# A change to a kernel

A Trainium2 kernel in Tile. Each change is traced through the code before it is run; then its result is given, and at the end why.

## The inputs

From the reference program:

~~~python
kernel_name = 'mk_pixart_resid_d4_seqx_r8_00f3ef'
~~~

The reference program's inputs, by name, type and shape:

~~~text
x: float32 [16, 64, 128]
cond_1024: float32 [16, 128]
ctx_1024: float32 [16, 64, 128]
mask_BxS_bf0: bool [16, 64]
mask_BxS2_bf0: bool [16, 64]
L0_xcond_W_attn: float32 [64, 256]
L0_xcond_b_attn: float32 [64]
L0_xcond_W_comb: float32 [128, 256]
L0_xcond_b_comb: float32 [128]
L0_xcond_W_ih: float32 [128, 128]
L0_xcond_b_ih: float32 [128]
L0_xcond_W_hh: float32 [128, 128]
L0_xcond_b_hh: float32 [128]
L0_xcond_W_out: float32 [128, 128]
L0_xcond_b_out: float32 [128]
L0_ffn_router_w: float32 [128, 8]
L0_ffn_router_b: float32 [8]
L0_ffn_w1: float32 [8, 128, 512]
L0_ffn_b1: float32 [8, 512]
L0_ffn_gate: float32 [8, 512]
L0_ffn_w2: float32 [8, 512, 128]
L0_ffn_b2: float32 [8, 128]
L0_ffn_sw1: float32 [128, 256]
L0_ffn_sb1: float32 [256]
L0_ffn_sgate: float32 [256]
L0_ffn_sw2: float32 [256, 128]
L0_ffn_sb2: float32 [128]
L0_ffn_shared_weight: float32 []
L0_ffn_ln_g: float32 [128]
L0_ffn_ln_b: float32 [128]
L1_xcond_ln1_w: float32 [128]
L1_xcond_ln1_b: float32 [128]
L1_xcond_ln2_w: float32 [128]
L1_xcond_ln2_b: float32 [128]
L1_xcond_Wq: float32 [1024, 128]
L1_xcond_Wkv: float32 [2048, 128]
L1_xcond_Wo: float32 [128, 1024]
L1_ffn_clip_x: float32 [1]
L1_ffn_clip_down: float32 [1]
L1_ffn_w_gate: float32 [352, 128]
L1_ffn_w_up: float32 [352, 128]
L1_ffn_w_down: float32 [128, 352]
L2_xcond_n1_w: float32 [6, 256, 128]
L2_xcond_n1_b: float32 [6, 256]
L2_xcond_n2_w: float32 [6, 256, 128]
L2_xcond_n2_b: float32 [6, 256]
L2_xcond_n3_w: float32 [6, 256, 128]
L2_xcond_n3_b: float32 [6, 256]
L2_xcond_qkv_w: float32 [6, 384, 128]
L2_xcond_so_w: float32 [6, 128, 128]
L2_xcond_cq_w: float32 [6, 128, 128]
L2_xcond_ck_w: float32 [6, 128, 128]
L2_xcond_cv_w: float32 [6, 128, 128]
L2_xcond_co_w: float32 [6, 128, 128]
L2_xcond_f1_w: float32 [6, 512, 128]
L2_xcond_f1_b: float32 [6, 512]
L2_xcond_f2_w: float32 [6, 128, 512]
L2_xcond_f2_b: float32 [6, 128]
L2_ffn_Wr: float32 [128, 8]
L2_ffn_br: float32 [8]
L2_ffn_W1: float32 [8, 128, 512]
L2_ffn_b1: float32 [8, 512]
L2_ffn_W2: float32 [8, 512, 128]
L2_ffn_b2: float32 [8, 128]
L3_xcond_attn1_wq: float32 [128, 1024]
L3_xcond_attn1_wk: float32 [128, 1024]
L3_xcond_attn1_wv: float32 [128, 1024]
L3_xcond_attn1_wo: float32 [1024, 128]
L3_xcond_attn1_bo: float32 [128]
L3_xcond_attn2_wq: float32 [128, 1024]
L3_xcond_attn2_wk: float32 [128, 1024]
L3_xcond_attn2_wv: float32 [128, 1024]
L3_xcond_attn2_wo: float32 [1024, 128]
L3_xcond_attn2_bo: float32 [128]
L3_xcond_ff_w1: float32 [128, 1024]
L3_xcond_ff_b1: float32 [1024]
L3_xcond_ff_w2: float32 [512, 128]
L3_xcond_ff_b2: float32 [128]
L3_xcond_norm1_w: float32 [128, 256]
L3_xcond_norm1_b: float32 [256]
L3_xcond_norm2_w: float32 [128, 256]
L3_xcond_norm2_b: float32 [256]
L3_xcond_norm3_w: float32 [128, 256]
L3_xcond_norm3_b: float32 [256]
L3_ffn_gate_w: float32 [128, 8]
L3_ffn_w1: float32 [8, 128, 512]
L3_ffn_b1: float32 [8, 512]
L3_ffn_w2: float32 [8, 512, 128]
L3_ffn_b2: float32 [8, 128]
~~~

## The kernel

This version passes the check below. Parts that the changes do not touch are left out, as marked.

~~~python
import math
import random
from contextlib import ExitStack
import numpy as np
import concourse.bass as bass
from concourse import mybir, bass_isa
F32 = mybir.dt.float32
I32 = mybir.dt.int32
U8 = mybir.dt.uint8
AF = mybir.ActivationFunctionType
ALU = mybir.AluOpType
AX = mybir.AxisListType
PSUM = bass.MemoryType.PSUM
B, T, D = 16, 64, 128
# ... lines 15 to 19 left out
EPS = 1e-5
# ... lines 21 to 24 left out
    at, n = {}, 0
    for name, a in parts:
        at[name] = (n, n + a.shape[1])
# ... lines 28 to 54 left out
    scan = np.ones((128, 1024))
# ... lines 56 to 58 left out
    parts = [
        ("ident", np.eye(128)),
        ("tri", (p[:, None] <= p[None, :]) & (half == half.T)),
        ("half16", half == (np.arange(16) % 2)[None, :]),
        ("par", half == ((np.arange(16) // 8) % 2)[None, :]),
        ("par2", half == np.arange(2)[None, :]),
# ... lines 65 to 71 left out
    packed, at = _pack([(n, np.asarray(a, np.float32)) for n, a in parts])
# ... lines 73 to 75 left out
    arrays, at = {}, {}
# ... lines 77 to 179 left out
        self.tc, self.nc, self.ins, self.at = tc, tc.nc, ins, at
        self.const = ctx.enter_context(tc.tile_pool(name="const", bufs=1))
# ... lines 182 to 189 left out
    def load(self, name, tag, parts=1, layout=None, pool=None, bufs=None):
        src = self.ins[name]
        rows, n = src.shape
        kw = {} if bufs is None else {"bufs": bufs}
        t = (pool or self.wts).tile([rows, n], F32, tag=tag, name=f"{name}_sb", **kw)
        step = -(-n // parts)
        for a in range(0, n, step):
            b = min(n, a + step)
            self.nc.sync.dma_start(out=t[:, a:b], in_=src[:, a:b])
        at = self.at.get(layout or name)
        if at is None:
            return t
        return lambda part: t[:, at[part][0]:at[part][1]]
# ... lines 203 to 206 left out
        self.onehot = self.load("onehot", "onehot", pool=self.const)
        self.onehot = self.onehot.rearrange("k (e m) -> k e m", m=128)
# ... lines 209 to 220 left out
    def s(self, shape, tag, bufs=None):
        self.n += 1
        kw = {} if bufs is None else {"bufs": bufs}
        return self.small.tile(shape, F32, tag=tag, name=f"{tag}_{self.n}", **kw)
    def tile(self, pool, shape, tag, bufs=None):
        self.n += 1
        kw = {} if bufs is None else {"bufs": bufs}
        return pool.tile(shape, F32, tag=tag, name=f"{tag}_{self.n}", **kw)
# ... lines 229 to 240 left out
        for _ in range(4):
# ... lines 242 to 248 left out
        st = self.s([128, NT, 6], "ln_st")
        mv = self.s([128, NT, 2], "ln_mv")
# ... lines 251 to 261 left out
    def to_features(self, ps, src, use, tag="pj"):
# ... lines 263 to 267 left out
    def to_tokens(self, ps, src, h, use, tag="pj"):
# ... lines 269 to 279 left out
        scan = self.c("scan")
# ... lines 281 to 325 left out
        for _ in range(2):
# ... lines 327 to 340 left out
        rs = tiny("s_r")
# ... lines 342 to 379 left out
                    t = self.tile(ps, [128, 4, 128], "pj")
# ... lines 381 to 387 left out
                t = self.tile(ps, [128, 512], "pj")
# ... lines 389 to 425 left out
                    t = self.tile(ps, [128, 4, 128], "pj")
# ... lines 427 to 450 left out
            xn = self.tile(pool, [128, NT, D], "xn")
            self.layernorm(x, xn)
            xT = self.tile(pool, [128, NTOK], "xT")
            self.to_features(ps, xn, lambda h, t: self.evac(h, xT[:, h * 512:(h + 1) * 512], t))
            lp = self.tile(ps, [128, 512], "pj")
# ... lines 456 to 484 left out
                t = self.tile(ps, [128, 512], "pj")
# ... lines 486 to 508 left out
                        t = self.tile(ps, [128, 512], "pj")
# ... lines 510 to 519 left out
                        t = self.tile(ps, [128, 512], "pj")
# ... lines 521 to 538 left out
                yn = self.tile(pool, [128, NT, D], "xn")
# ... lines 540 to 547 left out
        nc.scalar.activation(out, v, AF.Exp, scale=-1.0)
# ... lines 549 to 557 left out
        nc.scalar.activation(P, P, AF.Exp, scale=scale)
# ... lines 559 to 572 left out
            kvT = self.tile(pool, [128, B, 2, T], "kvT")
            xn = self.tile(pool, [128, NT, D], "xn", bufs=2)
# ... lines 575 to 587 left out
            xl = self.tile(pool, [128, NT, D], "xn", bufs=2)
# ... lines 589 to 606 left out
                        t = self.tile(ps, [128, 512], "pj")
# ... lines 608 to 611 left out
                    t = self.tile(ps, [128, 512], "pj")
# ... lines 613 to 616 left out
                        t = self.tile(ps, [128, 4, 128], "pj")
# ... lines 618 to 642 left out
        t = self.tile(ps, [128, 512], "pj")
# ... lines 644 to 650 left out
        part = slice(h * 4, (h + 1) * 4)
# ... lines 652 to 693 left out
                t = self.tile(ps, [128, 512], "pj")
# ... lines 695 to 704 left out
            t = self.tile(ps, [128, 512], "pj")
# ... lines 706 to 708 left out
            xn = self.tile(pool, [128, NT, D], "xn")
# ... lines 710 to 714 left out
            xT = self.tile(pool, [128, NTOK], "xT")
# ... lines 716 to 721 left out
                    tg, tu = self.tile(ps, [IQ, 512], "pj"), self.tile(ps, [IQ, 512], "pj")
# ... lines 723 to 736 left out
                t = self.tile(ps, [128, 512], "pj")
# ... lines 738 to 748 left out
        t = self.tile(ps, [128, 512], "pj")
        for k in range(6):
            self.mm(t[:, k * B:(k + 1) * B], w("ada")[:, k * 128:(k + 1) * 128], cond)
        ada = self.s([128, 6, B], "ada")
# ... lines 753 to 760 left out
        xn = self.tile(pool, [128, NT, D], "xn")
        self.layernorm(x, xn)
        xT = self.tile(pool, [128, NTOK], "xT")
# ... lines 764 to 780 left out
            t = self.tile(ps, [128, 512], "pj")
# ... lines 782 to 796 left out
            t = self.tile(ps, [128, 4, 128], "pj")
# ... lines 798 to 844 left out
                O = self.tile(ps, [128, 8, 18], "pj")
# ... lines 846 to 856 left out
                t = self.tile(ps, [128, 512], "pj")
# ... lines 858 to 860 left out
                t = self.tile(ps, [128, 512], "pj")
# ... lines 862 to 866 left out
        x0 = self.x
# ... lines 868 to 899 left out
                        t = self.tile(ps, [128, 512], "pj")
# ... lines 901 to 919 left out
                    t = self.tile(ps, [128, 512], "pj")
# ... lines 921 to 923 left out
                t = self.tile(ps, [128, 4, 128], "pj")
# ... lines 925 to 953 left out
        x0 = self.x
# ... lines 955 to 988 left out
class _Op:
    __slots__ = ("engine", "ns", "emit", "takes", "table", "home", "users", "homes", "tail", "waits", "slot", "k")
class _Plan:
# ... lines 992 to 996 left out
    def op(self, engine, ns, emit, deps=(), takes=None, on=None, peers=(), table=None):
        o = _Op()
        o.engine, o.ns, o.emit, o.takes, o.table = engine, ns, emit, takes, table
        o.home = o if on is None else on.home
        o.k, o.users, o.slot = len(self.ops), [], None
        deps = list({id(d): d for d in deps if d is not None}.values())
        peers = [d for d in peers if d is not None]
        for d in deps:
            d.users.append((o, True))
        for d in peers:
            d.users.append((o, False))
        o.waits = len(deps) + len(peers)
        o.homes = list({id(d.home): d.home for d in [*deps, *peers, o]}.values())
        self.ops.append(o)
        return o
    def hop(self, o, u):
        return self.HOP[o.engine] if u.engine != o.engine else 40
    def order(self, weight):
# ... lines 1015 to 1027 left out
        while can:
            best = None
            for o in can:
                at = max(clock[o.engine], ready[o.k])
                if o.takes is not None:
                    if self.kinds[o.takes][1] and waiting[o.takes][turn[o.takes]] is not o:
# ... lines 1034 to 1049 left out
            end = clock[o.engine] = at + ns
# ... lines 1051 to 1062 left out
    def run(self, tries=1):
        for o in reversed(self.ops):
            o.tail = o.ns + max(
                (u.tail + (self.hop(o, u) if full else -o.ns) for u, full in o.users), default=0)
        best = None
        for seed in range(tries):
            rng = random.Random(seed)
            shift = {}
            out = self.order(lambda o: 1.0 + (rng.random() - 0.5) * 0.02 * min(seed, 1))
            if out is not None and (best is None or out[-1][1] < best[-1][1]):
                best = out
        for _, _, o, s in best:
            if o.takes is not None:
                o.slot = (s, self.kinds[o.takes][0][s])
            o.emit(o.home.slot and o.home.slot[1])
        self.ops = []
        return best
class _Fast(_Net):
    LOW, HIGH = 1e-25, 1e25
    def __init__(self, ctx, tc, ins, at):
        self.tc, self.nc, self.ins, self.at, self.n = tc, tc.nc, ins, at, 0
        nc = self.nc
        self.const = ctx.enter_context(tc.tile_pool(name="const", bufs=1))
        self.wts = ctx.enter_context(tc.tile_pool(name="wts", bufs=1))
        self.xres = ctx.enter_context(tc.tile_pool(name="xres", bufs=2))
        self.small = ctx.enter_context(tc.tile_pool(name="small", bufs=2))
        self.x = self.xres.tile([128, NT, D], F32, tag="x", name="x_in")
        rows = ins["x"].rearrange("(i p) d -> p i d", p=128)
        for h in range(2):
            nc.sync.dma_start(out=self.x[:, h * 4:(h + 1) * 4, :], in_=rows[:, h * 4:(h + 1) * 4, :])
    def load_rest(self):
        nc, src = self.nc, self.ins["consts"]
        at = self.at["consts"]
        c = self.const.tile(list(src.shape), F32, tag="consts", name="consts_sb")
        cut = at["scan"][0]
        self.c = lambda part: c[:, at[part][0]:at[part][1]]
        self.ident = self.c("ident")
        nc.sync.dma_start(out=c[:, :cut], in_=src[:, :cut])
        self.ctx = self.const.tile([128, NT, D], F32, tag="ctx", name="ctx_tok")
        nc.sync.dma_start(out=self.ctx, in_=self.ins["ctx"].rearrange("(i p) d -> p i d", p=128))
        self.w0 = self.load("w0", "w0", parts=2)
        nc.sync.dma_start(out=c[:, cut:], in_=src[:, cut:])
        self.onehot = self.load("onehot", "onehot", pool=self.const)
        self.onehot = self.onehot.rearrange("k (e m) -> k e m", m=128)
        self.minus_half = self.const.tile([128, NT], F32, tag="minus_half", name="minus_half")
        nc.gpsimd.memset(self.minus_half, -0.5)
        self.moew = None
        self.extremes = self.const.tile([128, 2, 8], F32, tag="extremes", name="extremes")
        nc.gpsimd.memset(self.extremes, 1.0)
    def mm4(self, out, lhsT, rhs, start=True, stop=True):
        for k in range(4):
            rows = slice(32 * k, 32 * k + 32)
            self.mm(out[rows, :], lhsT[:, rows], rhs, start, stop)
# ... lines 1116 to 1119 left out
    def out_of_range(self):
        nc, tc = self.nc, self.tc
        with tc.tile_pool(name="check", bufs=1) as pool, tc.tile_pool(name="check_ps", bufs=1, space=PSUM) as ps:
# ... lines 1123 to 1140 left out
    def load(self, name, tag, parts=1, layout=None, pool=None, bufs=None):
        if tag in ("moe", "moe_b2"):
            pool = self.moew
        elif tag == "wd":
            pool = self.wide
        return super().load(name, tag, parts, layout, pool, bufs)
    def norm_half(self, x, h, out):
        nc = self.nc
        st, mv = self.s([128, 4, 6], "lh_st", 4), self.s([128, 4, 2], "lh_mv", 4)
# ... lines 1150 to 1154 left out
        nc.vector.tensor_scalar(v, mv[:, :, 1], EPS, None, ALU.add)
        nc.gpsimd.tensor_tensor(r, v, self.minus_half[:, 0:4], ALU.pow)
        nb = self.s([128, 4], "lh_nb", 4)
        nc.vector.scalar_tensor_tensor(nb, mv[:, :, 0], -1.0, r, ALU.mult, ALU.mult)
        for k in range(4):
# ... lines 1160 to 1162 left out
            else:
                nc.scalar.activation(
                    out[:, k, :], x[:, h * 4 + k, :], AF.Identity, bias=nb[:, k:k + 1], scale=r[:, k:k + 1])
    def exact_zero(self, pool, x, zero):
        nc, todo = self.nc, []
        def later(f):
            return lambda *a: todo.append(lambda: f(*a))
        TT, TS, STT = (later(f) for f in (
            nc.vector.tensor_tensor, nc.vector.tensor_scalar, nc.vector.scalar_tensor_tensor))
        full = lambda tag: self.tile(pool, [128, NT, D], tag)
        tiny = lambda tag: self.tile(pool, [128, NT], tag)
        scan = self.c("scan").rearrange("p (i d) -> p i d", d=D)
        def each(f, *a, halves=4):
            n = NT // halves
            for k in range(halves):
                cut = lambda v: v[:, k * n:(k + 1) * n] if isinstance(v, bass.AP) else v
                f(*(cut(v) for v in a))
        def groups(v, run, t):
            for k in range(4):
                flat = lambda a: a[:, 2 * k:2 * k + 2, :].rearrange("p i d -> p (i d)")
                todo.append(lambda r=flat(run), c=flat(scan), u=flat(v): nc.vector.tensor_tensor_scan(
                    r, c, u, 0.0, ALU.mult, ALU.add))
            g = run.rearrange("p i (g k) -> p i g k", k=32)[:, :, :, 31]
            TT(t, g[:, :, 0], g[:, :, 1], ALU.add)
            TT(t, t, g[:, :, 2], ALU.add)
            TT(t, t, g[:, :, 3], ALU.add)
        a16 = self.tile(pool, [128, NT, 16], "a16")
        TT(a16, x[:, :, 0:16], x[:, :, 16:32], ALU.add)
# ... lines 1191 to 1204 left out
        d, run, sq = full("d"), full("run"), full("e1")
# ... lines 1206 to 1217 left out
        for _ in range(4):
# ... lines 1219 to 1226 left out
        for _ in range(2):
# ... lines 1228 to 1241 left out
        rs = tiny("s_r")
# ... lines 1243 to 1263 left out
    def decoder(self):
# ... lines 1265 to 1267 left out
        with ExitStack() as st:
# ... lines 1269 to 1289 left out
                    t = self.tile(ps, [128, 512], "pj")
# ... lines 1291 to 1293 left out
                    t = self.tile(ps, [128, 512], "pj")
# ... lines 1295 to 1299 left out
                    t = self.tile(ps, [128, 512], "pj")
# ... lines 1301 to 1303 left out
                    t = self.tile(ps, [128, 4, 128], "pj")
# ... lines 1305 to 1308 left out
            with tc.tile_pool(name="d_rs", bufs=2) as rp, tc.tile_pool(name="d_rps", bufs=2, space=PSUM) as ps, \
# ... lines 1310 to 1341 left out
            with tc.tile_pool(name="d_ps2", bufs=2, space=PSUM) as ps:
                t = self.tile(ps, [128, 512], "pj")
# ... lines 1344 to 1347 left out
                    t = self.tile(ps, [128, 4, 128], "pj")
# ... lines 1349 to 1358 left out
                self.watch(6, RR.rearrange("p b t -> p (b t)"))
        self.x = out
    def plan_buffers(self, plan, pool):
# ... lines 1362 to 1368 stand in the diff
        bd = self.load(name + "_bd", "moe_b2")
        w1 = w("w1").rearrange("p (e c f) -> p e c f", e=E, c=4)
        w2 = w("w2").rearrange("p (e c d) -> p e c d", e=E, c=4)
        x0 = self.x
        x = self.new_x()
        with ExitStack() as st:
# ... lines 1375 to 1382 left out
            for kind, n, shape in self.NORM:
                buffers(kind, n, shape)
            tile = lambda shape, tag: self.tile(pool, shape, tag)
            xT, lg, cw = tile([128, NTOK], "xT"), tile([128, NT, E], "lg"), tile([128, NT * E + 1], "cw")
            cwv = cw[:, :NT * E].rearrange("p (i e) -> p i e", e=E)
            bias = w("b1")
            if gated:
                bias = tile([128, 4 * E], "b1g")
# ... lines 1391 to 1418 left out
            t = plan.op("PE", 250, lambda t: nc.tensor.transpose(t[:NT * E + 1, :128], cw, self.ident), [route], "tp")
# ... lines 1420 to 1422 left out
            for h in range(2):
# ... lines 1424 to 1426 left out
                for e in ([E] if shared else []) + list(range(E)):
# ... lines 1428 to 1460 left out
                    if e == 1:
                        t = plan.op("PE", 870, lambda t, h=h: self.mm(t, cT, bd[:, h * 512:(h + 1) * 512]), [cTo], "tp")
                        last = plan.op("DVE", 690, lambda _, t=t, acc=acc: nc.vector.tensor_tensor(
                            acc.rearrange("p k d -> p (k d)"), acc.rearrange("p k d -> p (k d)"), t.slot[1], ALU.add),
                            [t, last])
                if shared:
                    wide = [128, 4, D]
                    row = lambda n: w(n).unsqueeze(1).to_broadcast(wide)
                    base = plan.op("POOL", 1060, lambda _, h=h: nc.gpsimd.tensor_tensor(
                        half(x, h), half(x0, h), row("ln_b"), ALU.add))
                    xa, xb = self.half_norm(acc, last)
                    g = plan.op("DVE", 690, lambda t: nc.vector.tensor_tensor(t, t, row("ln_g"), ALU.mult),
                                [xa, xb], on=xa)
                    plan.op("DVE", 690, lambda _, h=h, g=g: nc.vector.tensor_tensor(
                        half(x, h), half(x, h), g.home.slot[1], ALU.add), [g, base])
# ... lines 1476 to 1478 left out
    def route(self, tile, lg, cw, deps):
        nc, plan = self.nc, self.plan
        four, three = [128, NT, E, E], [128, NT, E]
        mine, other = lg.unsqueeze(3).to_broadcast(four), lg.unsqueeze(2).to_broadcast(four)
        before = self.c("before").rearrange("p (e f) -> p e f", e=E).unsqueeze(1).to_broadcast(four)
        ra, rb, mx, ex = tile(four, "rank_a"), tile(four, "rank_b"), tile([128, NT], "mx"), tile(three, "ex")
        def top(_):
# ... lines 1486 to 1507 left out
    def heads_buffers(self, plan, pool, ps, many):
# ... lines 1509 to 1521 left out
        for kind, k, shape in self.NORM:
            buffers(kind, k, shape)
    def heads_half(self, h, x, wq, wk, wv, wo, inv, q, ks, vs, many, bias, top):
        nc, plan, n = self.nc, self.plan, 8 if many else 4
        kvq = self.kvq
        keys = lambda t: t.slot[1][:, 512:kvq]
        values = lambda t: t.slot[1][:, kvq:].rearrange("p (b j v) -> p b j v", j=2, v=65)
        oT = plan.op("SP", 0, lambda _: None, [q[0]], "oT")
        oTs, S = [], None
        def project(wt, src, cs):
            return lambda t: self.mm(t, wt[:, cs], src())
        def copy(engine, t, out):
            e = nc.scalar.copy if engine == "ACT" else nc.vector.tensor_copy
            return lambda _: e(out(), t.slot[1])
        for c in range(8):
            cs = slice(c * 128, (c + 1) * 128)
            B_ = plan.op("SP", 0, lambda _: None, [], "QKV", peers=[oT])
            t = plan.op("PE", 870, project(wq, q[1], cs), [q[0]], "pj", peers=[B_])
            qk = [plan.op("ACT", 600, copy("ACT", t, lambda B_=B_: B_.slot[1][:, 0:512]), [t], on=B_)]
            for g, (kdep, src) in enumerate(ks):
                t = plan.op("PE", 870, project(wk, src, cs), [kdep], "pj", peers=[B_])
                e = "ACT" if g and c % 2 else "DVE"
                qk.append(plan.op(e, 600, copy(e, t, lambda B_=B_, g=g: keys(B_)[:, g * 512:(g + 1) * 512]), [t], on=B_))
            vd = []
            for g in range(n // 4):
                def value(t, g=g, cs=cs):
                    for k in range(4):
                        self.mm(t[:, k * 128:(k + 1) * 128], vs[g * 4 + k][1](), wv[:, cs])
                t = plan.op("PE", 890, value, [d for d, _ in vs[g * 4:g * 4 + 4]], "pj", peers=[B_])
                e = "ACT" if not g and c % 2 == 0 else "DVE"
                def vcopy(_, t=t, g=g, e=e, B_=B_):
                    f = nc.scalar.copy if e == "ACT" else nc.vector.tensor_copy
                    f(values(B_)[:, g * 4:(g + 1) * 4, :, 0:64],
                      t.slot[1].rearrange("p (b j v) -> p b j v", b=4, j=2))
                vd.append(plan.op(e, 680, vcopy, [t], on=B_))
            if many or c % 2 == 0:
                S = plan.op("SP", 0, lambda _: None, qk, "S")
                Ss = []
            def scores(S, c=c, B_=B_):
                k, qs = keys(B_), B_.slot[1]
                for b in range(8):
                    for j in range(2):
                        r = slice(j * 64, j * 64 + 64)
                        query = qs[r, b * T:(b + 1) * T]
                        if many:
# ... lines 1567 to 1573 left out
            P = plan.op("ACT", 1030, lambda P, S=S: nc.scalar.activation(
                P.rearrange("p (j n) -> p j n", j=2), S.slot[1], AF.Exp, scale=0.125),
                [o for o, _, _ in Ss], "P", table="exp")
            for u, (_, B_, vd) in enumerate(Ss):
# ... lines 1578 to 1596 left out
                def normalise(t, Ov=Ov, iv=iv):
                    for a in range(2):
                        nc.vector.tensor_tensor(
                            t[:, a * 256:(a + 1) * 256].rearrange("p (i j v) -> p i j v", i=2, j=2),
                            Ov()[:, a, :, :, 0:64], iv[:, a].unsqueeze(3).to_broadcast([128, 2, 2, 64]), ALU.mult)
                On = plan.op("DVE", 860, normalise, [r, O], "On")
                t = plan.op("PE", 700, lambda t, On=On: [nc.tensor.transpose(
                    t[:, i * 128:(i + 1) * 128], On.slot[1][:, i * 128:(i + 1) * 128], self.ident)
                    for i in range(4)], [On], "pj", peers=[oT])
                oTs.append(plan.op("ACT", 600, lambda o, t=t, cc=cc: nc.scalar.copy(o[:, cc, :], t.slot[1]), [t], on=oT))
        flat = x.rearrange("p k d -> p (k d)")
        if bias is not None:
            top = plan.op("POOL", 1060, lambda _: nc.gpsimd.tensor_tensor(
# ... lines 1610 to 1613 left out
            def out(t, i=i):
                for c in range(8):
                    self.mm(t[:, i * 128:(i + 1) * 128], oT.slot[1][:, c, i * 128:(i + 1) * 128], wo[:, c, :],
                            c == 0, c == 7)
            ys.append(plan.op("PE", 1750, out, oTs, on=y, peers=[y]))
        return plan.op("DVE", 690, lambda t: nc.vector.tensor_tensor(flat, flat, t, ALU.add), [*ys, top], on=y)
    def perceiver(self):
        nc, tc = self.nc, self.tc
        w = self.load("w1", "w1", parts=4, pool=self.wide)
        x0 = self.x
        x = self.new_x()
        with ExitStack() as st:
# ... lines 1626 to 1629 left out
            kvT = self.tile(pool, [128, B, 2, T], "kvT")
            inv = self.tile(pool, [128, 2, 64], "inv")
            cond = self.w_cond()
            a, b = self.tile(pool, [128, B], "lat_a"), self.tile(pool, [128, B], "lat_b")
# ... lines 1634 to 1639 left out
            deps = []
            for h in range(2):
                bs, part = slice(h * 8, (h + 1) * 8), slice(h * 4, (h + 1) * 4)
# ... lines 1643 to 1652 stand in the diff
                    kvT[:, bs, 1, :], kvT[:, bs, 1, :], b[:, bs].unsqueeze(2).to_broadcast(wide), ALU.add), [l])
                cp = plan.op("POOL", 1060, lambda _, part=part: nc.gpsimd.tensor_copy(x[:, part, :], x0[:, part, :]))
                deps.append((c, l, cp))
            wo = w("wo").rearrange("p (c d) -> p c d", d=D)
            for h in range(2):
                c, l, cp = deps[h]
                kv = lambda b0, n: kvT[:, b0:b0 + n, :, :].rearrange("p b j t -> p (b j t)")
                q = (l, lambda h=h: kvT[:, h * 8:(h + 1) * 8, 1, :])
                ks = [(l, lambda b0=h * 8 + g * 4: kv(b0, 4)) for g in range(2)]
                vs = [(l, lambda b0=h * 8 + k: kv(b0, 1)) for k in range(8)]
                self.heads_half(h, x[:, h * 4:(h + 1) * 4, :], w("wq"), w("wk"), w("wv"), wo, inv[:, h, :],
                                q, ks, vs, True, None, cp)
            with tc.manual_schedule(engines=None):
                plan.run()
            self.watch(1, inv.rearrange("p h n -> p (h n)"))
        self.x = x
    def block(self):
        nc, tc = self.nc, self.tc
        w = self.load("w3", "w3", parts=8, pool=self.wide)
        x0 = self.x
        x = self.new_x()
        with ExitStack() as st:
# ... lines 1675 to 1680 left out
            buffers("G", 2, [128, 4, 512])
            buffers("ada", 1, [128, 6, B])
            inv = self.tile(pool, [128, 2, 2, 64], "inv")
# ... lines 1684 to 1703 stand in the diff
                        h, xh, w(f"q{s}"), w(f"k{s}"), w(f"v{s}"), w(f"o{s}").rearrange("p (c d) -> p c d", d=D),
                        inv[:, s - 1, h, :], (xT, own), [(kdep, kT)],
                        [(kdep, lambda kT=kT, k=k: kT()[:, k * 128:(k + 1) * 128]) for k in range(4)],
                        False, w(f"bor{s}"), tops[h])
            for h in range(2):
                self.glu_half(w, h, x[:, h * 4:(h + 1) * 4, :], x0, ada, tops[h])
            with tc.manual_schedule(engines=None):
                plan.run()
            self.watch(2, inv.rearrange("p s h n -> p (s h n)"))
        self.x = x
    def glu_half(self, w, h, x, x0, ada, top):
        nc, plan = self.nc, self.plan
        f1, f1b, f2 = w("f1"), w("f1b"), w("f2").rearrange("p (c d) -> p c d", c=4)
        xT = self.adaln_half(x, ada, 2, h, top)
        xb = plan.op("POOL", 1060, lambda _: nc.gpsimd.tensor_tensor(
            x, x, w("f2r").unsqueeze(1).to_broadcast([128, 4, D]), ALU.add), [xT])
        xb = plan.op("POOL", 1060, lambda _: nc.gpsimd.tensor_tensor(
            x, x, x0[:, h * 4:(h + 1) * 4, :], ALU.add), [xb])
        G = plan.op("SP", 0, lambda _: None, [xT], "G")
        gs = []
        for c in range(4):
            tg, ta = (plan.op("PE", 870, lambda t, k=k: self.mm(
                t, f1[:, k * 128:(k + 1) * 128], xT.home.slot[1]), [xT], "pj", peers=[G]) for k in (4 + c, c))
# ... lines 1727 to 1736 left out
        flat = x.rearrange("p k d -> p (k d)")
        return plan.op("DVE", 690, lambda _: nc.vector.tensor_tensor(flat, flat, t.slot[1], ALU.add), [t, xb])
    LPARTS = (("l_a", "ada", "adab"), ("l_s", "q", "o"), ("l_q", "cq", "co"), ("l_k", "ck", "cv"), ("l_f", "f1", "f2r"))
    def layers(self):
        nc, tc = self.nc, self.tc
        x0 = self.x
        out = self.new_x()
        with ExitStack() as st:
# ... lines 1745 to 1751 left out
            at = self.at["l"]
            for (kind, a, b), n in zip(self.LPARTS, (2, 1, 1, 2, 1)):
                buffers(kind, n, [128, at[b][1] - at[a][0]], True)
# ... lines 1755 to 1761 stand in the diff
            self.plan, self.inv = plan, self.tile(pool, [128, NL, 2, 2, 64], "inv")
            self.keep = []
            for k, n in (("s", 1), ("c", 2)):
                u8 = pool.tile([128, B], U8, tag="u8" + k, name="u8" + k)
                nc.sync.dma_start(out=u8, in_=self.ins["km_" + k])
                m8 = self.tile(pool, [128, B], "m8" + k)
                nc.vector.tensor_copy(m8, u8)
                nc.vector.tensor_scalar(m8, m8, -1.0, 1.0, ALU.mult, ALU.add)
                pk = self.tile(pool, [128, B, 16], "pk" + k)
                nc.vector.tensor_tensor(
                    pk, self.c("par").unsqueeze(1).to_broadcast([128, B, 16]),
                    m8.unsqueeze(2).to_broadcast([128, B, 16]), ALU.mult)
                self.keep.append(pk)
                for h in range(2):
                    buffers(f"kr{k}{h}", n, [128, 512], True)
                    vs = [self.tile(pool, [128, 8, 8, 18], f"V{k}{h}{v}") for v in range(n)]
                    for V in vs:
# ... lines 1779 to 1788 left out
            cs = [context(h) for h in range(2)]
# ... lines 1790 to 1792 left out
            tops = [None, None]
            for n in range(NL):
                w = self.layer_loads(n)
                kv = [self.keys_values(w, "c", cs[h], lambda h=h: ctxT[:, h * 512:(h + 1) * 512], h) for h in range(2)]
# ... lines 1797 to 1807 left out
    def layer_loads(self, n):
        nc, plan, at, src = self.nc, self.plan, self.at["l"], self.ins[f"l{n}"]
# ... lines 1810 to 1814 left out
        def part(name):
# ... lines 1816 to 1819 left out
        return part
    def layer_adapt(self, w):
        nc, plan, cond = self.nc, self.plan, self.w_cond()
        load, ada = w("ada")
        _, adab = w("adab")
        def project(t):
            for k in range(6):
                self.mm(t[:, k * B:(k + 1) * B], ada()[:, k * 128:(k + 1) * 128], cond)
        a = plan.op("SP", 0, lambda _: None, takes="ada")
        t = plan.op("PE", 1400, project, [load], "pj", peers=[a])
        def shift(a):
            nc.vector.tensor_tensor(
                a, t.slot[1][:, :6 * B].rearrange("p (k b) -> p k b", b=B),
                adab().unsqueeze(2).to_broadcast([128, 6, B]), ALU.add)
# ... lines 1834 to 1840 stand in the diff
                nc.vector.bn_stats(out=t[:, k, :], in_=x[:, k, :])
# ... lines 1842 to 1871 stand in the diff
        m = plan.op("DVE", 690, lambda a: nc.vector.tensor_tensor(
            view(a), view(t.slot[1]), part(2 * n), ALU.mult), [t, ada], "xT")
        return plan.op("POOL", 1060, lambda a: nc.gpsimd.tensor_tensor(
            view(a), view(a), part(2 * n + 1), ALU.add), [m, ada], on=m)
    def rotary_half(self, w, names, src, dep, take, peers=()):
# ... lines 1877 to 1879 left out
        u = plan.op("SP", 0, lambda _: None, [w(names[0])[0], dep], "u", peers=peers)
        us = []
        for k, (name, table) in enumerate(zip(names, ("cos", "sin"))):
            load, wt = w(name)
            t = plan.op("PE", 870, lambda t, wt=wt: self.mm(t, wt(), src()), [load, dep], "pj", peers=[u, *peers])
            us.append(plan.op("DVE", 690, lambda u, t=t, k=k, table=table: nc.vector.tensor_tensor(
                view(u[:, k, :]), view(t.slot[1]), self.c(table).unsqueeze(1).to_broadcast(wide), ALU.mult),
                [t], on=u))
        return plan.op("POOL", 1280, lambda r: nc.gpsimd.tensor_tensor(
            r, u.slot[1][:, 0, :], u.slot[1][:, 1, :], ALU.add), us, take)
    def keys_values(self, w, kind, dep, src, h):
        nc, plan = self.nc, self.plan
        c = "" if kind == "s" else "c"
        V = plan.op("SP", 0, lambda _: None, takes=f"V{kind}{h}")
        kr = self.rotary_half(w, (c + "k", c + "ks"), src, dep, f"kr{kind}{h}", [V])
        load, wv = w(c + "v")
        Vs = []
        for g in range(2):
            def values(t, g=g):
                for k in range(4):
                    bt = (g * 4 + k) * T
                    keys = src()[:, bt:bt + T]
# ... lines 1902 to 1909 left out
    def attend_half(self, w, kind, n, h, x, ada, kv, top):
# ... lines 1911 to 1914 left out
        src = lambda: xT.home.slot[1]
        qr = self.rotary_half(w, (c + "q", c + "qs"), src, xT, "qr")
        kr, Vs = self.keys_values(w, kind, xT, src, h) if kv is None else kv
        def copy(t, j):
            m = self.c("jmask")[:, j:j + 1]
            o = t.rearrange("p (b h q t) -> p b h q t", b=8, h=2, q=2)[:, :, j % 2, j // 2, :]
            r = qr.slot[1].rearrange("p (b t) -> p b t", t=T)
            if j == 3:
                nc.scalar.activation(o, r, AF.Copy, scale=m)
            else:
                nc.vector.tensor_scalar(o, r, m, None, ALU.mult)
        qx = plan.op("SP", 0, lambda _: None, [qr], "qx")
        qxs = [plan.op("ACT" if j == 3 else "DVE", 730 if j == 3 else 450, lambda t, j=j: copy(t, j), [qr], on=qx,
                       peers=[qx]) for j in (3, 0, 1, 2)]
# ... lines 1929 to 1950 left out
        for p in range(4):
            S = plan.op("PE", 950, lambda S, p=p: scores(S, p), [kr] + qxs, "S", peers=[O])
            P = plan.op("ACT", 1030, lambda P, S=S: nc.scalar.activation(
                P.rearrange("p (g c) -> p g c", g=4), S.slot[1][:, :, 0:256], AF.Exp,
                scale=1.0 / math.sqrt(8.0)), [S], "P", table="exp")
# ... lines 1956 to 1962 left out
            def normalise(t, Ov, inv):
                for i in range(2):
                    nc.vector.tensor_tensor(
                        t[:, i, :].rearrange("p (c j v) -> p c j v", c=8, j=2),
                        Ov()[:, i, :, 0:16].rearrange("p c (j v) -> p c j v", j=2),
                        inv[:, i, :, :].unsqueeze(3).to_broadcast([128, 8, 2, 8]), ALU.mult)
# ... lines 1969 to 1976 left out
            last = plan.op("DVE", 420, lambda _, xv=xv, t=t: nc.vector.tensor_tensor(
                xv, xv, t.slot[1][:, :256], ALU.add), [t, last])
        return last
    def ffn_half(self, w, h, x, ada, top, last):
        nc, plan = self.nc, self.plan
        xT = self.adaln_half(x, ada, 2, h, top)
        load, f1 = w("f1")
        f1b, f2, f2r = w("f1b")[1], w("f2")[1], w("f2r")[1]
        wide = [128, 4, D]
        xb = plan.op("POOL", 1060, lambda _: nc.gpsimd.tensor_tensor(
            x, x, f2r().unsqueeze(1).to_broadcast(wide), ALU.add), [xT, load])
        if last is not None:
            xb = plan.op("POOL", 1060, lambda _: nc.gpsimd.tensor_tensor(
# ... lines 1990 to 2004 left out
        t = plan.op("PE", 3550, project, [*hs, load], "pj")
        flat = x.rearrange("p k d -> p (k d)")
        return plan.op("DVE", 690, lambda _: nc.vector.tensor_tensor(flat, flat, t.slot[1], ALU.add), [t, xb])
# ... lines 2008 to 2018 left out
def _program(tc, ins, at, out, stages=range(8)):
    rows = out.rearrange("(i p) d -> p i d", p=128)
    nc = tc.nc
    with ExitStack() as ctx:
        net = _Fast(ctx, tc, ins, at)
        net.load_rest()
        run = lambda ks: [STAGES[k](net) for k in ks if k in stages]
        with tc.tile_pool(name="wide0", bufs=1) as net.wide:
            with tc.tile_pool(name="moew0", bufs=1) as net.moew:
                run((0, 1))
            run((2, 3))
        run((4,))
        with tc.tile_pool(name="moew1", bufs=1) as net.moew:
            with tc.tile_pool(name="wide1", bufs=1) as net.wide:
                run((5, 6))
            run((7,))
        nc.sync.dma_start(out=rows, in_=net.x)
        bad = net.out_of_range()
        r = nc.values_load(bad[0:1, 0:1], min_val=0, max_val=1,
                           skip_runtime_bounds_check_because="it is a comparison's result")
    with tc.If(r > 0), ExitStack() as ctx:
        net = _Net(ctx, tc, ins, at)
        for g, group in enumerate(GROUPS):
            with tc.tile_pool(name=f"again{g}", bufs=1) as net.wide:
                for k in group:
                    if k in stages:
                        STAGES[k](net)
        nc.sync.dma_start(out=rows, in_=net.x)
def kernel(**inputs):
# ... lines 2048 to 2053 left out
    for name, a in arrays.items():
        a = np.ascontiguousarray(a)
        feed[f"in_{name}"] = a
        ins[name] = nc.dram_tensor(f"in_{name}", a.shape, mybir.dt.from_np(a.dtype), kind="ExternalInput").ap()
# ... lines 2058 to 2062 left out
~~~

## The check

Each version is built for the chip and then run in the instruction-level simulator with its race detector on. The run must end, and the outputs must be finite and agree with the reference within bounds. A version can fail by a data race, a semaphore race, a deadlock, NaN or inf, wrong values, a read of memory that it has not written, or a refusal by the build. The simulator fills memory that was never written with NaN and refuses most reads of bytes that still belong to an earlier tile. Tile gives a tile its slot at its first write; tiles of one tag take their slots in the order in which the code first writes them, while other ready work may be reordered; a deadlock over slots is found when the kernel is built. The race detector takes semaphore waits and drains, with what follows from them, as order. Queue order serves between TensorE's matmuls and transposes, except in the row-tile case below; on another engine it does not order a compute instruction's write after an earlier compute instruction's read, whatever the distance. It also counts as data races, when nothing orders them, two engines on one PSUM bank and 32-partition quadrant, reads included; two matmuls from different row tiles of one tiling mode into one bank and quadrant; and two Pool instructions in which different Q7 cores both read or both write the same 16 partitions, the cores being counted from each operand's start partition. A wait on an engine's compute instruction covers its earlier compute instructions. Most reads of SBUF or PSUM bytes last written under another tensor's name are refused, padding included.

## Change 1, to the kernel above

~~~diff
--- before.py
+++ after.py
@@ -1362,7 +1362,7 @@
         def buffers(kind, n, shape, in_order=False, where=pool):
             plan.buffers(kind, [self.tile(where, shape, f"{kind}{k}") for k in range(n)], in_order)
         return buffers
-    NORM = (("st", 4, [128, 4, 6]), ("mv", 4, [128, 4, 2]), ("rs", 4, [128, 4, 3]), ("xn", 2, [128, 4, D]))
+    NORM = (("st", 4, [128, 4, 6]), ("mv", 4, [128, 4, 3]), ("rs", 4, [128, 4, 6]), ("xn", 2, [128, 4, D]))
     def moe(self, name, act, gated=False, shared=False):
         nc, tc = self.nc, self.tc
         w = self.load(name, "moe", parts=8)
@@ -1643,10 +1643,8 @@
                 t = self.half_features(self.half_norm(self.ctx[:, part, :], None))
                 c = plan.op("DVE", 690, lambda _, t=t, bs=bs: nc.vector.tensor_scalar(
                     kvT[:, bs, 0, :], view(t.slot[1]), w("ln1_w"), w("ln1_b"), ALU.mult, ALU.add), [t])
-                xa, xb = self.half_norm(x0[:, part, :], None)
-                y = self.tile(pool, [128, 4, D], f"once{h}")
-                y1 = plan.op("POOL", 1060, lambda _, y=y, xa=xa: nc.gpsimd.tensor_copy(y, xa.slot[1]), [xa, xb])
-                t = self.half_features(self.half_norm(y, y1))
+                xh = x0[:, part, :]
+                t = self.half_features(self.half_scaled(xh, self.half_stats(xh, None, True)[1], 3))
                 l = plan.op("DVE", 690, lambda _, t=t, bs=bs: nc.vector.tensor_tensor(
                     kvT[:, bs, 1, :], view(t.slot[1]), a[:, bs].unsqueeze(2).to_broadcast(wide), ALU.mult), [t])
                 l = plan.op("POOL", 1060, lambda _, bs=bs: nc.gpsimd.tensor_tensor(
@@ -1684,20 +1682,22 @@
             ctxT = self.tile(pool, [128, NTOK], "ctxT")
             part = lambda name: (None, lambda: w(name))
             ada = self.layer_adapt(part)
-            cs, tops = [], []
+            cs, tops, firsts = [], [], []
             for h in range(2):
                 xh = x[:, h * 4:(h + 1) * 4, :]
                 t = plan.op("PE", 900, lambda t, h=h: [nc.tensor.transpose(
                     t[:, k * 128:(k + 1) * 128], self.ctx[:, h * 4 + k, :], self.ident) for k in range(4)], (), "pj")
                 cs.append(plan.op("ACT", 600, lambda _, h=h, t=t: nc.scalar.copy(
                     ctxT[:, h * 512:(h + 1) * 512], t.slot[1]), [t]))
-                xa, xb = self.half_norm(x0[:, h * 4:(h + 1) * 4, :], None)
-                tops.append(plan.op("POOL", 1060, lambda _, xh=xh, xa=xa: nc.gpsimd.tensor_copy(
-                    xh, xa.slot[1]), [xa, xb]))
+                x0h = x0[:, h * 4:(h + 1) * 4, :]
+                once, twice = self.half_stats(x0h, None, True)
+                firsts.append(self.half_scaled(x0h, twice, 3))
+                xa, xb = self.half_scaled(x0h, once, 0, xh)
+                tops.append(plan.op("SP", 0, lambda _: None, [xa, xb]))
             for s in (1, 2):
                 for h in range(2):
                     xh = x[:, h * 4:(h + 1) * 4, :]
-                    xT = self.adaln_half(xh, ada, s - 1, h, tops[h])
+                    xT = self.adaln_half(xh, ada, s - 1, h, tops[h], firsts[h] if s == 1 else None)
                     own = lambda xT=xT: xT.home.slot[1]
                     kdep, kT = (xT, own) if s == 1 else (cs[h], lambda h=h: ctxT[:, h * 512:(h + 1) * 512])
                     tops[h] = self.heads_half(
@@ -1755,7 +1755,7 @@
             for kind, n, shape in (
                 ("xn", 2, [128, 4, D]), ("xT", 3, [128, 512]), ("u", 3, [128, 2, 512]), ("qr", 2, [128, 512]),
                 ("qx", 2, [128, 2048]), ("On", 4, [128, 2, D]), ("oT", 4, [128, 256]),
-                ("st", 4, [128, 4, 6]), ("mv", 4, [128, 4, 2]), ("rs", 4, [128, 4, 3]), ("ada", 2, [128, 6, B]),
+                ("st", 4, [128, 4, 6]), ("mv", 4, [128, 4, 3]), ("rs", 4, [128, 4, 6]), ("ada", 2, [128, 6, B]),
                 ("P", 8, [128, 1024]),
             ):
                 buffers(kind, n, shape, kind == "ada")
@@ -1834,7 +1834,7 @@
             g = a.rearrange("p (n s) b -> p n s b", s=2)[:, :, 0, :]
             nc.vector.tensor_scalar(g, g, 1.0, None, ALU.add)
         return plan.op("DVE", 470, shift, [t, load], on=a)
-    def half_norm(self, x, top):
+    def half_stats(self, x, top, twice=False):
         nc, plan = self.nc, self.plan
         def stats(t):
             for k in range(4):
@@ -1842,30 +1842,50 @@
         st = plan.op("DVE", 1160, stats, [top], "st")
         def aggregate(t):
             for k in range(4):
-                nc.vector.bn_aggr(out=t[:, k, :], in_=st.slot[1][:, k, :])
+                nc.vector.bn_aggr(out=t[:, k, 0:2], in_=st.slot[1][:, k, :])
+            nc.vector.tensor_scalar(t[:, :, 2], t[:, :, 1], EPS, None, ALU.add)
+        mv = plan.op("DVE", 820, aggregate, [st], "mv")
+        at = lambda o, j: o.home.slot[1][:, :, j]
+        rs = plan.op("POOL", 1030, lambda t: nc.gpsimd.tensor_tensor(
+            t[:, :, 0], at(mv, 2), self.minus_half[:, 0:4], ALU.pow), [mv], "rs")
+        shift = lambda o, j: plan.op("DVE", 200, lambda t: nc.vector.scalar_tensor_tensor(
+            t[:, :, j + 2], at(mv, 0), -1.0, t[:, :, j], ALU.mult, ALU.mult), [o, mv], on=rs)
+        once = shift(rs, 0)
+        if not twice:
+            return once
+        def variance(t):
+            nc.vector.tensor_tensor(t[:, :, 1], at(mv, 1), t[:, :, 0], ALU.mult)
+            nc.vector.tensor_tensor(t[:, :, 1], t[:, :, 1], t[:, :, 0], ALU.mult)
             nc.vector.tensor_scalar(t[:, :, 1], t[:, :, 1], EPS, None, ALU.add)
-        mv = plan.op("DVE", 820, aggregate, [st], "mv")
-        rs = plan.op("POOL", 1030, lambda t: nc.gpsimd.tensor_tensor(
-            t[:, :, 0], mv.slot[1][:, :, 1], self.minus_half[:, 0:4], ALU.pow), [mv], "rs")
-        rs = plan.op("DVE", 200, lambda t: nc.vector.scalar_tensor_tensor(
-            t[:, :, 2], mv.slot[1][:, :, 0], -1.0, t[:, :, 0], ALU.mult, ALU.mult), [rs, mv], on=rs)
+        v = plan.op("DVE", 540, variance, [rs, mv], on=rs)
+        v = plan.op("POOL", 1030, lambda t: nc.gpsimd.tensor_tensor(
+            t[:, :, 4], t[:, :, 1], self.minus_half[:, 0:4], ALU.pow), [v], on=rs)
+        v = plan.op("DVE", 180, lambda t: nc.vector.tensor_tensor(
+            t[:, :, 3], t[:, :, 0], t[:, :, 4], ALU.mult), [v], on=rs)
+        return once, shift(v, 3)
+    def half_scaled(self, x, rs, j=0, out=None):
+        nc, plan = self.nc, self.plan
         def normalise(t, engine, ks):
             for k in ks:
-                r, b = (rs.home.slot[1][:, k, j:j + 1] for j in (0, 2))
+                r, b = (rs.home.slot[1][:, k, i:i + 1] for i in (j, j + 2))
+                o = (t if out is None else out)[:, k, :]
                 if engine == "DVE":
-                    nc.vector.tensor_scalar(t[:, k, :], x[:, k, :], r, b, ALU.mult, ALU.add)
+                    nc.vector.tensor_scalar(o, x[:, k, :], r, b, ALU.mult, ALU.add)
                 else:
-                    nc.scalar.activation(t[:, k, :], x[:, k, :], AF.Identity, bias=b, scale=r)
-        xa = plan.op("ACT", 940, lambda t: normalise(t, "ACT", (0, 1)), [rs], "xn")
-        xb = plan.op("DVE", 700, lambda t: normalise(t, "DVE", (2, 3)), [rs], on=xa, peers=[xa])
+                    nc.scalar.activation(o, x[:, k, :], AF.Identity, bias=b, scale=r)
+        xa = plan.op("ACT", 940, lambda t: normalise(t, "ACT", (0, 1)), [rs], "xn" if out is None else None)
+        xb = plan.op("DVE", 700, lambda t: normalise(t, "DVE", (2, 3)), [rs],
+                     on=xa if out is None else None, peers=[xa])
         return xa, xb
+    def half_norm(self, x, top):
+        return self.half_scaled(x, self.half_stats(x, top))
     def half_features(self, n, kind="pj"):
         xa, xb = n
         return self.plan.op("PE", 900, lambda t: [self.nc.tensor.transpose(
             t[:, k * 128:(k + 1) * 128], xa.slot[1][:, k, :], self.ident) for k in range(4)], [xa, xb], kind)
-    def adaln_half(self, x, ada, n, h, top):
+    def adaln_half(self, x, ada, n, h, top, xn=None):
         nc, plan = self.nc, self.plan
-        t = self.half_features(self.half_norm(x, top))
+        t = self.half_features(xn or self.half_norm(x, top))
         bs, wide = slice(h * 8, (h + 1) * 8), [128, 8, T]
         view = lambda a: a.rearrange("p (b t) -> p b t", t=T)
         part = lambda k: ada.home.slot[1][:, k, bs].unsqueeze(2).to_broadcast(wide)
~~~

### Trace

1. The diff, hunk by hunk.
   - `NORM` and the list in `layers`: `mv` grows from `[128,4,2]` to `[128,4,3]` and `rs` from `[128,4,3]` to `[128,4,6]`, four buffers each.
   - `perceiver`: the chain of `half_norm`, a Pool copy into `once{h}` and a second `half_norm` becomes one `half_stats(..., True)[1]` and `half_scaled(..., 3)`.
   - `block`: the Pool copy into `xh` becomes `half_scaled(x0h, once, 0, xh)` plus an SP marker. `firsts[h]` holds the doubly normalised half and is passed to `adaln_half` for `s == 1`.
   - `half_norm` is split into `half_stats` and `half_scaled`. `aggregate` writes `mv` column 2, and `rs` gains columns 3 to 5.
   - `adaln_half` takes an optional `xn`.

2. Columns of `mv`. `bn_aggr(out=t[:, k, 0:2], ...)` gives mean and variance for k = 0, 1, 2, 3. Then `tensor_scalar(t[:, :, 2], t[:, :, 1], EPS, None, ALU.add)` reads column 1 after all four writes. Pool's power reads `at(mv, 2)`. Column 1 now keeps the bare variance, where the old code overwrote it. Does any printed reader still expect variance plus EPS in column 1? The only other one is `variance`, which wants it bare. All three columns are written under that `mv` tile before they are read.

3. Columns of `rs`. Power writes 0. `shift(rs, 0)` writes 0+2 = 2. `variance` writes 1. The second power reads 1 and writes 4. The product 0 × 4 goes to 3. `shift(v, 3)` reads 3 and writes 5. The highest index is 5 in a width of 6. `half_scaled` with j = 0 reads 0 and 2, and with j = 3 reads 3 and 5. No column is read before its writer: `variance` depends on `[rs, mv]`, each later op on `[v]`, and the last shift on `[v, mv]`. `j` is a parameter of the `shift` lambda, so the closures do not share it. `v` is rebound, but the emitted lambdas do not use `v`.

4. Values. With variance s and r = (s+e)^-0.5, the first normalisation gives y = (x-m)r. Its mean is 0 and its variance s·r². The second scale is (s·r²+e)^-0.5, so the composite scale is r times that and the shift is -m times the composite. The code computes s·r by the first multiply, s·r² by the second, adds EPS, raises to -0.5, multiplies by r, and forms -m times the result. The algebra matches two normalisations without affine terms. The dropped piece is the rounding residue of y's mean, about fp32 level unless the mean dwarfs the deviation; nothing printed makes it do so.

5. Same-engine reads after writes: `variance` has three Vector instructions in a row on column 1. The Trainium skill says, on the Vector engine, that the pipeline drain does not by itself make a same-engine read after write safe. The dependencies run through ordinary tile views of one tile, for which Tile puts in the waits. The ops are emitted outside any `tile_critical` region in the printed lines. Pool's power against Vector's neighbours is cross-engine on the same tile and tracked likewise. The `once` shift reads column 0 and writes column 2, which later columns do not touch.

6. Operands: the two-input Vector ops have both SBUF inputs starting at partition 0, so the quadrant hazard is absent. Pool touches no PSUM. Each Pool power reads and writes all 128 partitions from start 0, so each Q7 core keeps its own 16.

7. Plan lifetimes. Could an `mv` or `rs` slot be handed on while still needed? `o.homes` collects the homes of `deps`, `peers` and the op itself. Every op in the chain with `on=rs` has the `rs` home, and the readers of `mv` list it in deps. Both `half_scaled` ops list a shift whose home is `rs`. In `perceiver` the `once` shift has no reader, yet its own homes include `rs`. The releasing lines are left out, but the sets they would use are complete.

8. Ops with no slot. With `out=xh`, `takes` is None and `on` is None, so `home` is the op itself and `slot` None. `o.emit(o.home.slot and o.home.slot[1])` passes None. `o = (t if out is None else out)[:, k, :]` then picks `out` without indexing None. For k = 0, 1 ACT writes and for k = 2, 3 Vector writes, so all four rows of the half are covered. `firsts[h]` takes `"xn"`, so `xa.slot[1]` in `half_features` exists.

9. Deadlock over `xn`: there are two buffers. `firsts[0]` and `firsts[1]` can take both. Each is freed by the transpose of `adaln_half` for `s == 1`, which needs only `[xa, xb]` and a `pj` slot. That transpose does not wait for a third `xn`; the copies into `xh` take none. With h = 0 and h = 1 there are two `st`, two `mv` and two `rs`, against four each. No cycle appears.

10. Order on `x` in `block`. Formerly `adaln_half(xh, ..., tops[h])` read `xh` after the copy, so `xT` implied the copy. Now for `s == 1` `xT` comes from `firsts[h]` and does not imply it. Who then orders the in-place bias add of `heads_half` after the write of `xh`? The call passes `tops[h]`, an SP op depending on both `xa` and `xb`. The final add lists `[*ys, top]`, where `top` is the bias op. The dependency list of that bias op stands in lines 1610 to 1613, left out. The parameter `top` is received there and rebound, which leaves room for the old one in the list, but that is not shown. If it held only `q[0]`, emission order would decide: `once` is ready two Pool powers ahead, at least in part, and `xT` still has scaling, transpose, multiply and Pool add to run, so the copy tends to be emitted first anyway.

11. Later rounds: for s = 2, `tops[h]` is the Vector add returned by `heads_half`, and `xn` is None, so `half_norm(x, top)` runs as formerly. `glu_half` and `ffn_half` call `adaln_half` with the default. `xn or self.half_norm(...)` sees a non-empty tuple for `s == 1`.

12. `perceiver`: the stats read `x0[:, part, :]` and the scaling reads it again, passed as argument `x`, so the loop variable `xh` is not captured late. `x0` is not written in this stage; `cp` writes only `x`. The two `once{h}` tiles of 2 KiB per partition disappear.

13. Space: `mv` grows 16 bytes and `rs` 48 bytes per buffer and partition, four of each, so 256 bytes before padding. That is small.

14. Weighing: the columns, closures, slots and algebra close. The riskiest new access is the write of `xh` by ACT and Vector, no longer implied by `xT` before Pool's bias add; the line that carries it is `tops.append(plan.op("SP", 0, lambda _: None, [xa, xb]))` with `tops[h]` handed to `heads_half`. A wrong order there is only possible. The forecast is that the version passes.

Verdict before the run: it passes the check (chance of passing: 84 in 100).

### Result

The version read memory that it had not written, or went out of bounds.

~~~text
RuntimeError: Attempt to read data for sbuf tensor kvT_522_5055 (id: 252) accessed memory that's potentially conflicting with
  - e2_33_126 (line 228, 
~~~

## Trying a fix

The message, cut after "line 228,", says that a read of `kvT` met bytes last written as `e2`. In `perceiver`, `ks` and `vs` read both j planes of `kvT` but name only `l`. Plane 0 is written by `c`, which no printed op depends on, so its tail is its own 690 and it yields to everything urgent. The old l passed two norms and a copy; the change cut this to one norm, so a projection can be emitted before `c`. The repair must put `c` before every reader; the Pool add that makes the final `l` precedes them all. In `block`, the writes of `xh` behind `tops` likewise lost their place before `xT`; whether the bias op waits on `top` is not printed, so the last op of `adaln_half` takes that edge too.

~~~diff
--- before.py
+++ after.py
@@ -1649,5 +1649,5 @@
                     kvT[:, bs, 1, :], view(t.slot[1]), a[:, bs].unsqueeze(2).to_broadcast(wide), ALU.mult), [t])
                 l = plan.op("POOL", 1060, lambda _, bs=bs: nc.gpsimd.tensor_tensor(
-                    kvT[:, bs, 1, :], kvT[:, bs, 1, :], b[:, bs].unsqueeze(2).to_broadcast(wide), ALU.add), [l])
+                    kvT[:, bs, 1, :], kvT[:, bs, 1, :], b[:, bs].unsqueeze(2).to_broadcast(wide), ALU.add), [l, c])
                 cp = plan.op("POOL", 1060, lambda _, part=part: nc.gpsimd.tensor_copy(x[:, part, :], x0[:, part, :]))
                 deps.append((c, l, cp))
@@ -1893,5 +1893,5 @@
             view(a), view(t.slot[1]), part(2 * n), ALU.mult), [t, ada], "xT")
         return plan.op("POOL", 1060, lambda a: nc.gpsimd.tensor_tensor(
-            view(a), view(a), part(2 * n + 1), ALU.add), [m, ada], on=m)
+            view(a), view(a), part(2 * n + 1), ALU.add), [m, ada, xn and top], on=m)
     def rotary_half(self, w, names, src, dep, take, peers=()):
         nc, plan = self.nc, self.plan
~~~

Every q, key and value projection of a half now follows both writes of its `kvT` planes. `c` needs only the context norm and a transpose, never `l`, so no cycle arises, and its home has no slot. In `block`, `xn and top` is the SP marker for the first round and None otherwise, which `op` filters out; it too holds no slot. No space is added. A later stage could still hide another fault, but the balance favours a pass. Chance of passing: 88 in 100.

The patched version passed the check.

The run confirms that the two edges together pass the check; the patched version was not run on a chip. The edge from `c` cures the fault but orders more than needed: `q` reads plane 1 alone, yet also waits for `c`. The edge `xn and top` makes `xT` wait for the writes of `xh`. It is a precaution for left-out lines; no run tested it alone.

## Why change 1 failed

The rule comes from the check: most reads of bytes last written under another tensor's name are refused. A Tile wait comes from the access history of instructions already emitted, so the plan must emit a write before its reader.

Before the change nothing but timing protected the reads. Up to `xa` the costs on the way to `l` were 4150 + 1060 + 4150 = 9360, hops aside; they are now 5900.

A chip would be harmed (not run): a write emitted later cannot hold back the earlier read. The projection would use stale data and give wrong keys or values.

The trace in hindsight. The omission lies in step 12. It visited `perceiver` and checked the new inputs and `cp`, but never asked who orders the readers of `kvT` after both of its writers. The printed lines showed it: `ks = [(l, ...)]` and `vs = [(l, ...)]` stand beside a `kv` that spans both values of the third axis, and `c, l, cp = deps[h]` unpacks a `c` that no later op receives.

Step 7 checked only the homes of the statistics tiles. Step 10 asked the right kind of question, whether a shortened chain still implies a write, but asked it only of `xh` in `block`, and there leaned on a copy that "tends to be emitted first". Its count there is wrong as well: `once` follows the first Pool power and the doubly normalised shift needs one more, so `once` is one Pool power ahead, not two. The patched version adds an edge at that place as well, but no run shows a fault there.

Step 14 was wrong: it named the write of `xh` as the riskiest new access and forecast a pass, while the access that failed was a read of `kvT`.

To carry over. When a change shortens or removes ops in a list-scheduled plan, check that every reader of a shared buffer names, directly or through another op, every op that writes the part it reads. An op whose result is read but which appears in no dependency or peer list of a later op may be placed before that read by timing alone.
